# A change to a kernel

A Trainium2 kernel in raw Bass. Each change is traced through the code before it is run; then its result is given, and at the end why.

## The inputs

From the reference program:

~~~python
kernel_name = 'mk_seq_postln_d1_jaxref_r4_5f6fe2'
~~~

The reference program's inputs, by name, type and shape:

~~~text
L0_attn_x: float32 [2, 2048, 256]
L0_attn_Wq: float32 [256, 1024]
L0_attn_Wk: float32 [256, 1024]
L0_attn_Wv: float32 [256, 1024]
L0_attn_Wproj: float32 [1024, 256]
L0_attn_q_rms_w: float32 [64]
L0_attn_k_rms_w: float32 [64]
L0_attn_omega: float32 [16]
L0_attn_u: float32 [16, 64]
L0_ffn_w1_w: float32 [1024, 256]
L0_ffn_w1_s: float32 [1024]
L0_ffn_w2_w: float32 [1024, 256]
L0_ffn_w2_s: float32 [1024]
L0_ffn_h1_w: float32 [1024, 1024]
L0_ffn_h1_s: float32 [1024]
L0_ffn_h2_w: float32 [1024, 1024]
L0_ffn_h2_s: float32 [1024]
L0_ffn_w3_w: float32 [256, 1024]
L0_ffn_w3_s: float32 [256]
~~~

## The kernel

This version passes the check below. Parts that the changes do not touch are left out, as marked.

~~~python
import concourse.bass as bass
from concourse import mybir
from contextlib import ExitStack
F32 = mybir.dt.float32
F32R = mybir.dt.float32r
ACT = mybir.ActivationFunctionType
ALU = mybir.AluOpType
AX = mybir.AxisListType
B, T, C = 2, 2048, 256
H, D = 16, 64
HID = 1024
P = 128
TT = T // P
KC = C // P
QB = 512
NQB = T // QB
TQ = QB // P
NEG = -1.0e30
EPS_RMS, EPS_U, EPS_LN = 1e-5, 1e-6, 1e-5
CQ, CK, CG, CV = 0, D, 2 * D, 2 * D + 1
WCOLS = 3 * D + 2
ONE = WCOLS - 1
R_BIAS, R_SHIFT = D, 96
EXT = R_SHIFT + 1
UNITS = [(qb, kt) for qb in range(NQB) for kt in range(TQ * (qb + 1))]
MAXES = [(qt, kc) for qt in range(TT) for kc in range(qt // TQ + 1)]
NU, NM = len(UNITS), len(MAXES)
LAG = 2
ER = 4
HR, LR = 4, 2
LEAD = 4
PARTS = 4
TP = TT // PARTS
NPJ = TT // 2
NTR = 2 * NQB + NQB
NYM = TQ
NXT = TT // 2
PAIRS = H // 2
WPC = C + 2
OUTS = NQB * NYM
SOFTPLUS_PARTS = 7
GATE_PARTS = SOFTPLUS_PARTS + 2
GATE = 23
WP_MADE = 2
GP_CONSTANTS = 19 + H + 2
BEFORE = 2 * NU
MX_BEFORE, SP_BEFORE = 5 * NU, 8 * NU
def block_end(qb):
    return sum(1 for q, _ in UNITS if q <= qb)
def group_end(qb):
    return sum(1 for qt, _ in MAXES if qt // TQ <= qb)
def segment_steps(main, turned, projected, more, new_x):
    extra = []
    if turned:
        extra += [(0.0, ("bias",))] + [(0.04 + 0.04 * c, ("values in", c)) for c in range(PARTS)]
        extra += [(0.01 + 0.03 * i, ("turn", i)) for i in range(2 * NQB)]
        last_turn = 0.01 + 0.03 * (2 * NQB - 1)
        for v, (qt, kc) in enumerate(MAXES):
            qb = qt // TQ
            at = max(0.10 + 0.84 * v / (NM - 1), 0.01 + 0.03 * (2 * qb + 1) + 0.02)
            extra.append((at, ("max", v)))
            if v + 1 == group_end(qb):
                extra.append((at, ("negmax", qb)))
                extra.append((max(at + 0.03, last_turn + 0.02 + 0.001 * qb), ("shift", qb)))
    if new_x:
        extra += [(-1.0, ("new x", j)) for j in range(NXT)]
    if projected:
        extra += [(0.26 + 0.025 * j, ("project", j)) for j in range(NPJ)]
        extra += [(0.47 + 0.02 * c, ("square", c)) for c in range(PARTS)]
        extra += [(0.57, ("sumsq",))] + [(0.58 + 0.03 * c, ("power", c)) for c in range(PARTS)]
        extra += [(0.71, ("gate a", 0)), (0.72, ("gate a", 1)), (0.73, ("gate exp",)),
                  (0.74, ("gate b", 0)), (0.76, ("gate b", 1))]
        extra += [(0.78 + 0.022 * i, ("gate c", i)) for i in range(GATE_PARTS)]
    if more:
        extra += [(0.60, ("weights",))]
    if main:
        extra += [(0.02, ("output weights",))]
    extra.sort(key=lambda e: e[0])
    length = [min(TQ, TQ * (qb + 1) - kt) for qb, kt in UNITS]
    steps, done, outs = [], 0, []
    def tile(name, u):
        if u < NU if main else u >= NU:
            steps.append((name, u % NU, False if main else True))
        elif main and turned:
            steps.append((name, u - NU, True))
    if not main:
        steps = [step for _, step in extra]
        if not turned:
            return steps
    for u in range(LEAD if main else NU, NU + LEAD):
        tile("scores", u)
        tile("split", u - 1)
        qb, kt = UNITS[(u - LAG) % NU]
        tile("values", u - LAG)
        if main and u - LAG < NU and kt == TQ * (qb + 1) - 1:
            steps.append(("split output", qb))
            outs += [(u + 1 + i // 2, ("out", qb, i)) for i in range(NYM)]
        done += length[u % NU]
        while outs and outs[0][0] <= u:
            steps.append(outs.pop(0)[1])
        while main and extra and (extra[0][0] * sum(length) <= done or u == NU - 1):
            steps.append(extra.pop(0)[1])
    assert not outs
    return steps
def attention(nc, x, wq, wk, wv, wproj, q_rms_w, k_rms_w, omega, u, sum_dram):
    ctx = ExitStack()
    with ctx:
        def sb(name, shape, dt=F32):
            return ctx.enter_context(nc.sbuf_tensor(name, shape, dt))
        def pb(name):
            return ctx.enter_context(nc.psum_tensor(name, [P, 512], F32))
        def sem(name):
            return ctx.enter_context(nc.semaphore(name))
        ident_r = sb("ident_r", [P, P], F32R)
        ident = ident_r.bitcast(F32)
        mask_kq = sb("mask_kq", [P, P], F32R)
        mask_qk = sb("mask_qk", [P, P], F32R)
        acc = sb("acc", [P, TT, C])
        xt_hi = sb("xt_hi", [P, KC, T], F32R)
        xt_lo = sb("xt_lo", [P, KC, T], F32R)
        w_in = sb("w_in", [P, KC, WCOLS])
        w_hi = sb("w_hi", [P, KC, WCOLS], F32R)
        w_lo = sb("w_lo", [P, KC, WCOLS], F32R)
        wg_tmp = sb("wg_tmp", [P, KC, D])
        raw = sb("raw", [P, TT, WCOLS])
        values = [sb(f"values{i}", [P, TT, 2 * D], F32R) for i in range(2)]
        value0_lo = [sb(f"value0_lo{i}", [P, TT], F32R) for i in range(2)]
        x_rows = [sb(f"x_rows{i}", [P, 2, C]) for i in range(2)]
        k_tok = sb("k_tok", [P, TT, EXT])
        q_tok = sb("q_tok", [P, TT, EXT])
        k_split = [sb(f"k_split{i}", [P, T], F32R) for i in range(2)]
        q_twice = [sb(f"q_twice{i}", [P, T], F32R) for i in range(2)]
        k_ext = [sb(f"k_ext{i}", [P, T], F32R) for i in range(2)]
        q_ext = [sb(f"q_ext{i}", [P, T], F32R) for i in range(2)]
        q_max = sb("q_max", [P, T], F32R)
        bias = [sb(f"bias{i}", [P, TT, NQB]) for i in range(2)]
        away = sb("away", [P, TT, NQB])
        key_no = sb("key_no", [P, TT])
        exps = sb("exps", [P, ER, QB])
        p_hi = sb("probs_hi", [P, HR, QB], F32R)
        p_lo = sb("probs_lo", [P, LR, QB], F32R)
        yt_hi = sb("yt_hi", [P, QB], F32R)
        yt_lo = sb("yt_lo", [P, QB], F32R)
        recip = sb("recip", [P, TQ])
        mask_f = exps[:, 2, 0:2 * P].rearrange("p (a q) -> p a q", a=2)
        ident_f = exps[:, 3, 0:P]
        wp_in = sb("wp_in", [P, WPC])
        wp_hi = sb("wp_hi", [P, WPC], F32R)
        wp_lo = sb("wp_lo", [P, WPC], F32R)
        sumsq = sb("sumsq", [P, 2, TT])
        mean_sq = sb("mean_sq", [P, 2, TT])
        rs = sb("rs", [P, 2, TT])
        power = sb("power", [P, 2 * TT])
        g = sb("g", [P, 10, TT])
        c_hi = sb("c_hi", [P, TT], F32R)
        jc_hi = sb("jc_hi", [P, TT], F32R)
        maxes = sb("maxes", [P, TT, NQB])
        neg_max = sb("neg_max", [P, TT], F32R)
        omega_eff = sb("omega_eff", [P, H])
        slopes = sb("slopes", [P, H])
        u_gate = sb("u_gate", [P, H, D])
        u_norm = sb("u_norm", [P, 2, H])
        half = sb("half", [P, H])
        one = sb("one", [P, KC])
        qk_w = sb("qk_w", [P, D])
        rms_in = wg_tmp
        ps_s = [pb(f"ps_s{i}") for i in range(2)]
        ps_m = [pb(f"ps_m{i}") for i in range(2)]
        ps_v = pb("ps_v")
        ps_p = pb("ps_p")
        ps_t = pb("ps_t")
        ps_y = pb("ps_y")
        s_par = sem("s_par")
        s_cg = sem("s_cg")
        s_cv = sem("s_cv")
        s_ce = sem("s_ce")
        s_pw = sem("s_pw")
        s_const = sem("s_const")
        x_in = sem("x_in")
        xr_in = [sem(f"xr_in{i}") for i in range(2)]
        w_load = sem("w_load")
        v_in = sem("v_in")
        bias_done = sem("bias_done")
        wg_t = sem("wg_t")
        wg_done = sem("wg_done")
        w_done = sem("w_done")
        wp_load = sem("wp_load")
        wp_done = sem("wp_done")
        pj_full = sem("pj_full")
        pj_free = sem("pj_free")
        sq_done = sem("sq_done")
        ss_part = sem("ss_part")
        ms_done = sem("ms_done")
        rs_done = sem("rs_done")
        nrm = sem("nrm")
        gate = sem("gate")
        gate_e = sem("gate_e")
        tok_done = sem("tok_done")
        tr_full = sem("tr_full")
        tr_free = sem("tr_free")
        qk_hi = sem("qk_hi")
        dup = [[sem(f"dup{i}{qb}") for qb in range(NQB)] for i in range(2)]
        mx_full = sem("mx_full")
        mx_free = sem("mx_free")
        nm_done = sem("nm_done")
        st_full = sem("st_full")
        ex_done = sem("ex_done")
        pv_done = sem("pv_done")
        sp_done = sem("sp_done")
        yh_done = sem("yh_done")
        yl_done = sem("yl_done")
        vh_done = sem("vh_done")
        ym_full = sem("ym_full")
        ym_free = sem("ym_free")
        yt_done = sem("yt_done")
        sum_out = sem("sum_out")
        recip_done = sem("recip_done")
        class Segment:
            def __init__(self, main, turned, projected, h_projected, w, h_w, slot, pair=-1, h_next=None, ym=0, new_x=False, batch=0):
                self.main, self.turned, self.projected, self.h_projected = main, turned, projected, h_projected
                self.w, self.h_w, self.slot, self.other = w, h_w, slot, 1 - slot
                self.pair, self.h_next, self.ym, self.new_x = pair, h_next, ym, new_x
                self.ym_last = ym - NXT if new_x else ym
                self.batch = batch
                self.steps = segment_steps(main is not None, turned is not None, projected is not None,
                                           w is not None, new_x)
            def attended(self, ahead):
                return (self.turned, self.other, self.pair + self.slot) if ahead else (self.main, self.slot, self.pair)
        def over_heads(eng, begin, segment, end):
            begin()
            segment(Segment(None, None, 0, 0, 1, 1, 1))
            segment(Segment(None, 0, 1, 1, 2, 2, 1))
            def pair_of(first, hp, batch):
                g = 2 * (first + hp)
                ym = NXT * (batch + 1) + OUTS * g
                h = 2 * hp
                segment(Segment(g, g + 1, g + 2, h + 2, g + 3, h + 3, 0, first + hp, h + 1, ym, batch=batch))
                return g, h, ym
            for batch in range(B):
                first = batch * PAIRS
                with eng.Fori(0, PAIRS - 2) as hp:
                    g, h, ym = pair_of(first, hp, batch)
                    segment(Segment(g + 1, g + 2, g + 3, h + 3, g + 4, h + 4, 1, first + hp, h + 2, ym + OUTS, batch=batch))
                hp = PAIRS - 2
                g, h, ym = pair_of(first, hp, batch)
                more = batch + 1 < B
                segment(Segment(g + 1, g + 2, g + 3, h + 3, g + 4 if more else None, 0, 1, first + hp, h + 2, ym + OUTS, batch=batch))
                pair = first + PAIRS - 1
                g, h, ym = g + 2, h + 2, ym + 2 * OUTS
                if more:
                    segment(Segment(g, g + 1, g + 2, 0, g + 3, 1, 0, pair, h + 1, ym + NXT, new_x=True, batch=batch))
                    segment(Segment(g + 1, g + 2, g + 3, 1, g + 4, 2, 1, pair, 0, ym + NXT + OUTS, batch=batch))
                else:
                    segment(Segment(g, g + 1, None, 0, None, 0, 0, pair, h + 1, ym, batch=batch))
                    segment(Segment(g + 1, None, None, 0, None, 0, 1, pair, None, ym + OUTS, batch=batch))
                end(batch)
        block = ctx.enter_context(nc.Block())
        @block.sync
        def _(sp):
            for w, src in ((rms_in[:, 0, :], q_rms_w), (rms_in[:, 1, :], k_rms_w), (omega_eff[:], omega),
                           (u_gate[:].rearrange("p h d -> p (h d)"), u.rearrange("h d -> (h d)"))):
                sp.dma_start(w, src.partition_broadcast(P)).then_inc(s_par, 16)
            def load_weights(n, h):
                sp.wait_ge(w_done, 2 * n + 1)
                for dst, src in ((CQ, wq), (CK, wk), (CV, wv)):
                    sp.dma_start(w_in[:, :, dst:dst + D],
                                 src[:, bass.ds(h * D, D)].rearrange("(k p) d -> p k d", p=P)).then_inc(w_load, 16)
            def load_x_rows(batch, ym, j):
                if j >= 2:
                    sp.wait_ge(ym_full, 1 + ym + j - 1)
                row = batch * T + 2 * j * P
                sp.dma_start(x_rows[j % 2][:], x[row:row + 2 * P, :].rearrange("(t p) c -> p t c", p=P)).then_inc(xr_in[j % 2], 16)
            def load_acc(batch):
                sp.dma_start(acc[:], x[batch * T:(batch + 1) * T, :].rearrange("(t p) c -> p t c", p=P)).then_inc(x_in, 16)
            def load_output_weights(h):
                sp.dma_start(wp_in[0:D, 0:C], wproj[bass.ds(h * D, D), :]).then_inc(wp_load, 16)
                sp.dma_start(wp_in[D:P - 1, 0:C], wproj[bass.ds(h * D + 1, D - 1), :]).then_inc(wp_load, 16)
            def begin():
                load_weights(0, 0)
                sp.wait_ge(s_cg, WP_MADE)
                load_output_weights(0)
                for j in range(NXT):
                    load_x_rows(0, 0, j)
                load_acc(0)
            def segment(sg):
                if sg.new_x:
                    for j in range(NXT):
                        load_x_rows(1, sg.ym_last, j)
                for qc in range(NQB):
                    if sg.turned is not None:
                        n, s = sg.turned, sg.other
                        cols = slice(qc * QB, (qc + 1) * QB)
                        sp.wait_ge(qk_hi, 2 * NQB * n + (1 + 2 * qc + 1))
                        sp.dma_start(k_split[s][0:D, cols].bitcast(F32), k_ext[s][0:D, cols].bitcast(F32)).then_inc(dup[s][qc], 16)
                        sp.wait_ge(qk_hi, 2 * NQB * n + (1 + 2 * qc + 2))
                        sp.dma_start(q_twice[s][0:D, cols].bitcast(F32), q_max[0:D, cols].bitcast(F32)).then_inc(dup[s][qc], 16)
                        sp.dma_start(q_twice[s][D:P, cols].bitcast(F32), q_max[0:D, cols].bitcast(F32)).then_inc(dup[s][qc], 16)
                    if qc == 0 and sg.h_next is not None:
                        sp.wait_ge(wp_done, 2 * sg.main + (1 + 2))
                        load_output_weights(sg.h_next)
                if sg.w is not None:
                    load_weights(sg.w, sg.h_w)
            def end(batch):
                for qb in range(NQB):
                    tiles = slice(qb * TQ, (qb + 1) * TQ)
                    sp.wait_ge(ym_free, 1 + NXT * B + OUTS * H * (batch + 1) - NYM * (NQB - 1 - qb))
                    sp.dma_start(sum_dram[batch * T + qb * QB:batch * T + (qb + 1) * QB, :].rearrange("(t p) c -> p t c", p=P),
                                 acc[:, tiles, :]).then_inc(sum_out, 16)
                sp.wait_ge(sum_out, 16 * NQB * (batch + 1))
                if batch + 1 < B:
                    load_acc(batch + 1)
            over_heads(sp, begin, segment, end)
        @block.gpsimd
        def _(gp):
            made = [0]
            def link(ins):
                made[0] += 1
                ins.then_inc(s_cg, 1)
                gp.wait_ge(s_cg, made[0])
            link(nc.gpsimd.memset(wp_in[:], 0.0))
            link(nc.gpsimd.affine_select(out=wp_in[:, C:C + 1], in_=wp_in[:, C:C + 1], compare_op=ALU.not_equal, fill=1.0,
                                        base=1 - P, pattern=[[0, 1]], channel_multiplier=1))
            assert made[0] == WP_MADE
            link(nc.gpsimd.memset(exps[:, 2:4, 0:2 * P], 0.0))
            link(nc.gpsimd.memset(k_tok[:], 0.0))
            link(nc.gpsimd.memset(q_tok[:], 0.0))
            link(nc.gpsimd.memset(raw[:], 0.0))
            link(nc.gpsimd.memset(power[:], -0.5))
            link(nc.gpsimd.memset(half[:], 0.5))
            link(nc.gpsimd.memset(one[:], 1.0))
            link(nc.gpsimd.memset(w_in[:, :, CG:CG + 1], 0.0))
            link(nc.gpsimd.memset(w_in[:, :, ONE:ONE + 1], 0.0))
            for h in range(H):
                link(nc.gpsimd.memset(slopes[:, h:h + 1], 2.0 ** (-0.5 * (h + 1))))
            link(nc.gpsimd.affine_select(out=ident_f, in_=ident_f, compare_op=ALU.not_equal, fill=1.0, base=0,
                                        pattern=[[-1, P]], channel_multiplier=1))
            link(nc.gpsimd.affine_select(out=mask_f[:, 0, :], in_=mask_f[:, 0, :], compare_op=ALU.is_ge, fill=NEG,
                                        base=0, pattern=[[1, P]], channel_multiplier=-1))
            link(nc.gpsimd.affine_select(out=mask_f[:, 1, :], in_=mask_f[:, 1, :], compare_op=ALU.is_ge, fill=NEG,
                                        base=0, pattern=[[-1, P]], channel_multiplier=1))
            link(nc.gpsimd.memset(k_tok[:, :, R_SHIFT:R_SHIFT + 1], 1.0))
            for r in range(2):
                link(nc.gpsimd.iota(q_tok[:, :, R_BIAS + r:R_BIAS + r + 1], pattern=[[-P, TT], [0, 1]], base=0,
                                   channel_multiplier=-1, allow_small_or_imprecise_dtypes=True))
            link(nc.gpsimd.memset(q_tok[:, :, R_BIAS + 2:R_BIAS + 4], 1.0))
            link(nc.gpsimd.iota(key_no[:], pattern=[[P, TT]], base=0, channel_multiplier=1,
                               allow_small_or_imprecise_dtypes=True))
            link(nc.gpsimd.iota(away[:], pattern=[[P, TT], [-QB, NQB]], base=0, channel_multiplier=1,
                               allow_small_or_imprecise_dtypes=True))
            link(nc.gpsimd.iota(raw[:].rearrange("p t c -> p (t c)")[D:D + 2, 0:T], pattern=[[0, NQB], [-1, QB]], base=0, channel_multiplier=0,
                               allow_small_or_imprecise_dtypes=True))
            assert made[0] == GP_CONSTANTS
            gp.wait_ge(s_cv, 2)
            nc.gpsimd.tensor_tensor(u_norm[:, 1, :], u_norm[:, 0, :], half[:], ALU.pow).then_inc(s_pw, 1)
            gp.sem_inc(w_done, 1)
            gp.sem_inc(wp_done, 1)
            def split_weights(n):
                gp.wait_ge(w_load, 48 * (n + 1))
                gp.wait_ge(wg_done, n + 2)
                gp.wait_ge(pj_full, NPJ * n + 1)
                nc.gpsimd.tensor_tensor(w_hi[:], w_in[:], one[:].unsqueeze(2).broadcast_to([P, KC, WCOLS]), ALU.mult).then_inc(w_done, 1)
                gp.wait_ge(w_done, 2 * n + (1 + 1))
                nc.gpsimd.tensor_tensor(w_lo[:], w_in[:], w_hi[:].bitcast(F32), ALU.subtract).then_inc(w_done, 1)
            def begin():
                split_weights(0)
            def segment(sg):
                for step in sg.steps:
                    if step[0] == "weights":
                        split_weights(sg.w)
                    if step[0] == "values in":
                        n = sg.turned
                        c = step[1]
                        tiles = slice(c * TP, (c + 1) * TP)
                        v_hi = values[sg.other][:, tiles, 0:D]
                        gp.wait_ge(pj_free, NPJ * n + (1 + NPJ))
                        gp.wait_ge(pv_done, NU * n + (BEFORE - NU))
                        nc.gpsimd.tensor_tensor(v_hi, raw[:, tiles, CV:CV + D],
                                                one[:, 0:1].unsqueeze(2).broadcast_to([P, TP, D]), ALU.mult).then_inc(vh_done, 1)
                        gp.wait_ge(vh_done, PARTS * n + (c + 1))
                        nc.gpsimd.tensor_tensor(value0_lo[sg.other][:, tiles], raw[:, tiles, CV],
                                                v_hi[:, :, 0].bitcast(F32), ALU.subtract)
                        nc.gpsimd.tensor_tensor(values[sg.other][:, tiles, D:2 * D - 1], raw[:, tiles, CV + 1:CV + D],
                                                v_hi[:, :, 1:D].bitcast(F32), ALU.subtract).then_inc(v_in, 1)
                    if step[0] == "square":
                        n = sg.projected
                        gp.wait_ge(pj_free, NPJ * n + (1 + NPJ))
                        if sg.turned is not None:
                            gp.wait_ge(tr_free, NTR * sg.turned + (1 + 2 * NQB))
                        tiles = slice(step[1] * TP, (step[1] + 1) * TP)
                        nc.gpsimd.tensor_tensor(k_tok[:, tiles, 0:D], raw[:, tiles, CK:CK + D], raw[:, tiles, CK:CK + D], ALU.mult)
                        nc.gpsimd.tensor_tensor(q_tok[:, tiles, 0:D], raw[:, tiles, CQ:CQ + D], raw[:, tiles, CQ:CQ + D],
                                                ALU.mult).then_inc(sq_done, 1)
                    if step[0] == "power":
                        n = sg.projected
                        gp.wait_ge(ms_done, n + 2)
                        cut = slice(step[1] * 2 * TP, (step[1] + 1) * 2 * TP)
                        nc.gpsimd.tensor_tensor(rs[:].rearrange("p a t -> p (a t)")[:, cut],
                                                mean_sq[:].rearrange("p a t -> p (a t)")[:, cut], power[:, cut],
                                                ALU.pow).then_inc(rs_done, 1)
                    if step[0] == "output weights":
                        gp.wait_ge(wp_load, 32 * (sg.main + 1))
                        gp.wait_ge(ym_full, sg.ym_last + 1)
                        nc.gpsimd.tensor_tensor(wp_hi[:], wp_in[:], one[:, 0:1].broadcast_to([P, WPC]), ALU.mult).then_inc(wp_done, 1)
                        gp.wait_ge(wp_done, 2 * sg.main + (1 + 1))
                        nc.gpsimd.tensor_tensor(wp_lo[:], wp_in[:], wp_hi[:].bitcast(F32), ALU.subtract).then_inc(wp_done, 1)
            over_heads(gp, begin, segment, lambda batch: None)
        @block.scalar
        def _(act):
            nc.scalar.preload_act_table(ACT.Exp)
            act.wait_ge(s_cv, 4)
            nc.scalar.activation(g[:, 1, :], g[:, 0, :], ACT.Exp).then_inc(s_ce, 1)
            act.sem_inc(pj_free, 1)
            act.sem_inc(v_in, 1)
            act.sem_inc(qk_hi, 1)
            act.sem_inc(ex_done, BEFORE)
            def turn_x(j, ym):
                act.wait_ge(ym_full, 1 + ym + j + 1)
                nc.scalar.activation(xt_hi[:, :, j * 2 * P:(j + 1) * 2 * P],
                                     ps_y[:].rearrange("p (k t) -> p k t", k=KC), ACT.Copy).then_inc(yt_done, 1)
            def begin():
                for j in range(NXT):
                    turn_x(j, 0)
            def segment(sg):
                for step in sg.steps:
                    if step[0] == "scores":
                        u_ = step[1]
                        n, slot, _ = sg.attended(step[2])
                        qb, kt = UNITS[u_]
                        off = max(0, kt - TQ * qb) * P
                        act.wait_ge(st_full, NU * n + (u_ + 1))
                        act.wait_ge(pv_done, NU * n + (BEFORE + u_ + 1 - HR))
                        nc.scalar.activation(p_hi[:, u_ % HR, off:QB], ps_s[u_ % 2][:, off:QB], ACT.Exp,
                                             bias=bias[slot][:, kt, qb:qb + 1])
                        act.wait_ge(sp_done, NU * n + (SP_BEFORE + u_ + 1 - ER))
                        nc.scalar.activation(exps[:, u_ % ER, off:QB], ps_s[u_ % 2][:, off:QB], ACT.Exp,
                                             bias=bias[slot][:, kt, qb:qb + 1]).then_inc(ex_done, 1)
                    if step[0] == "new x":
                        turn_x(step[1], sg.ym_last)
                    if step[0] == "project":
                        m, j = sg.projected, step[1]
                        act.wait_ge(pj_full, NPJ * m + (1 + j + 1))
                        if j == 0:
                            act.wait_ge(gate, GATE * m + 1)
                            act.wait_ge(v_in, PARTS * m + 1)
                        nc.scalar.activation(raw[:, 2 * j:2 * j + 2, 0:ONE],
                                             ps_p[:, 0:2 * WCOLS].rearrange("p (t c) -> p t c", t=2)[:, :, 0:ONE],
                                             ACT.Copy).then_inc(pj_free, 1)
                    if step[0] == "gate exp":
                        act.wait_ge(gate, GATE * sg.projected + (1 + 2))
                        nc.scalar.activation(g[:, 1, :], g[:, 0, :], ACT.Exp).then_inc(gate_e, 1)
                    if step[0] == "turn":
                        m, i = sg.turned, step[1]
                        cols = slice((i // 2) * QB, (i // 2 + 1) * QB)
                        dst = (k_ext[sg.other], q_max)[i % 2]
                        if i % 2 and sg.main is not None:
                            act.wait_ge(mx_full, NM * m)
                            act.wait_ge(dup[sg.slot][i // 2], 48 * (sg.pair + 1))
                        act.wait_ge(tr_full, NTR * m + (1 + i + 1))
                        nc.scalar.activation(dst[0:EXT, cols], ps_t[0:EXT, :], ACT.Copy).then_inc(qk_hi, 1)
                    if step[0] == "split output":
                        qb = step[1]
                        act.wait_ge(pv_done, NU * sg.main + (BEFORE + block_end(qb)))
                        act.wait_ge(ym_full, 1 + (sg.ym + NYM * qb if qb else sg.ym_last))
                        nc.scalar.activation(yt_hi[:], ps_v[:], ACT.Copy).then_inc(yh_done, 1)
            over_heads(act, begin, segment, lambda batch: None)
        @block.vector
        def _(dve):
            def softplus(link, x_ap, out_ap, part):
                e, s, z, p, r = (g[:, i, :] for i in (1, 2, 3, 4, 5))
                if part == 0:
                    link(nc.vector.tensor_scalar(s, e, 2.0, None, ALU.add))
                    link(nc.vector.reciprocal(r, s))
                if part == 1:
                    link(nc.vector.tensor_tensor(s, e, r, ALU.mult))
                    link(nc.vector.tensor_tensor(z, s, s, ALU.mult))
                if part == 2:
                    link(nc.vector.tensor_scalar(p, z, 1.0 / 15, None, ALU.mult))
                for k in {2: (13,), 3: (11, 9), 4: (7, 5), 5: (3,)}.get(part, ()):
                    link(nc.vector.scalar_tensor_tensor(p, p, 1.0 / k, z, ALU.add, ALU.mult))
                if part == 5:
                    link(nc.vector.scalar_tensor_tensor(p, p, 1.0, s, ALU.add, ALU.mult))
                if part == 6:
                    link(nc.vector.tensor_scalar(r, x_ap, 0.0, None, ALU.max))
                    link(nc.vector.scalar_tensor_tensor(out_ap, p, 2.0, r, ALU.mult, ALU.add))
            count = [0]
            def link(ins):
                count[0] += 1
                ins.then_inc(s_cv, 1)
                dve.wait_ge(s_cv, count[0])
            dve.wait_ge(s_par, 64)
            dve.wait_ge(s_cg, GP_CONSTANTS)
            link(nc.vector.tensor_tensor(exps[:, 0:2, :].rearrange("p a (h d) -> p (a h) d", d=D), u_gate[:], u_gate[:], ALU.mult))
            link(nc.vector.tensor_reduce(u_norm[:, 0, :], exps[:, 0:2, :].rearrange("p a (h d) -> p (a h) d", d=D), AX.X, ALU.add))
            link(nc.vector.tensor_scalar(g[:, 6, :], omega_eff[:], 0.0, None, ALU.add))
            link(nc.vector.scalar_tensor_tensor(g[:, 0, :], g[:, 6, :], -1.0, g[:, 6, :], ALU.mult, ALU.min))
            dve.wait_ge(s_ce, 1)
            for part in range(SOFTPLUS_PARTS):
                softplus(link, g[:, 6, :], g[:, 7, :], part)
            link(nc.vector.tensor_tensor(omega_eff[:], g[:, 7, :], slopes[:], ALU.mult))
            dve.wait_ge(s_pw, 1)
            link(nc.vector.tensor_scalar(u_norm[:, 0, :], u_norm[:, 1, :], EPS_U, None, ALU.max))
            link(nc.vector.reciprocal(u_norm[:, 1, :], u_norm[:, 0, :]))
            link(nc.vector.tensor_tensor(u_gate[:], u_gate[:], u_norm[:, 1, :].unsqueeze(2).broadcast_to([P, H, D]), ALU.mult))
            link(nc.vector.tensor_scalar(rms_in[:, 1, :], rms_in[:, 1, :], D ** -0.5, None, ALU.mult))
            link(nc.vector.tensor_tensor(u_gate[:], u_gate[:], rms_in[:, 1:2, :].broadcast_to([P, H, D]), ALU.mult))
            link(nc.vector.tensor_tensor(qk_w[:], rms_in[:, 0, :], rms_in[:, 1, :], ALU.mult))
            nc.vector.tensor_copy(ident_r[:], ident_f)
            nc.vector.tensor_copy(mask_kq[:], mask_f[:, 0, :])
            nc.vector.tensor_copy(mask_qk[:], mask_f[:, 1, :])
            rows = raw[:].rearrange("p t c -> p (t c)")[:, 0:T]
            for i in range(2):
                link(nc.vector.tensor_copy(q_ext[i][D:P, :], q_tok[D:P, :, R_BIAS + 4:R_BIAS + 5].broadcast_to([D, TT, P])))
                link(nc.vector.tensor_copy(q_ext[i][D:D + 2, :], rows[D:D + 2, :]))
            for i in range(2):
                link(nc.vector.tensor_copy(values[i][:, :, 2 * D - 1:2 * D], q_tok[:, :, R_BIAS + 2:R_BIAS + 3]))
            nc.vector.memset(mean_sq[:], 1.0).then_inc(s_const, 1)
            dve.sem_inc(wg_done, 1)
            dve.sem_inc(ms_done, 1)
            dve.sem_inc(gate, 1)
            dve.sem_inc(tr_free, 1)
            dve.sem_inc(mx_free, MX_BEFORE)
            dve.sem_inc(nm_done, 1)
            dve.sem_inc(ym_free, 1)
            dve.sem_inc(nrm, 1)
# ... lines 525 to 527 left out
            def turn_x(j, yt):
                dve.wait_ge(yt_done, yt + j + 1)
                cols = slice(j * 2 * P, (j + 1) * 2 * P)
                nc.vector.tensor_tensor(xt_lo[:, :, cols], ps_y[:].rearrange("p (k t) -> p k t", k=KC),
                                        xt_hi[:, :, cols].bitcast(F32), ALU.subtract).then_inc(ym_free, 1)
            def gate_weights(n, h):
                dve.wait_ge(w_load, 48 * (n + 1))
                dve.wait_ge(wg_done, n + 1)
                nc.vector.tensor_tensor(wg_tmp[:], w_in[:, :, CK:CK + D],
                                        u_gate[:, bass.ds(h, 1), :].broadcast_to([P, KC, D]), ALU.mult).then_inc(wg_t, 1)
                dve.wait_ge(wg_t, n + 1)
                nc.vector.tensor_reduce(w_in[:, :, CG:CG + 1], wg_tmp[:], AX.X, ALU.add).then_inc(wg_done, 1)
            def begin():
                gate_weights(0, 0)
                for j in range(NXT):
                    turn_x(j, 0)
            def segment(sg):
                m, s = sg.turned, sg.other
                gcount = [0]
                def glink(ins):
                    gcount[0] += 1
                    ins.then_inc(gate, 1)
                    dve.wait_ge(gate, GATE * sg.projected + (1 + gcount[0]))
                for step in sg.steps:
# ... lines 552 to 555 left out
                    if step[0] == "split":
                        u_ = step[1]
                        n, _, _ = sg.attended(step[2])
                        qb, kt = UNITS[u_]
                        off = max(0, kt - TQ * qb) * P
                        dve.wait_ge(ex_done, NU * n + (BEFORE + u_ + 1))
                        dve.wait_ge(pv_done, NU * n + (BEFORE + u_ + 1 - LR))
                        nc.vector.tensor_tensor(p_lo[:, u_ % LR, off:QB], exps[:, u_ % ER, off:QB], p_hi[:, u_ % HR, off:QB].bitcast(F32),
                                                ALU.subtract).then_inc(sp_done, 1)
                    if step[0] == "bias":
# ... lines 566 to 575 left out
                    if step == ("gate a", 0):
                        dve.wait_ge(rs_done, PARTS * (sg.projected + 1))
                        glink(nc.vector.tensor_tensor(g[:, 6, :], raw[:, :, CG], rs[:, 0, :], ALU.mult))
                        glink(nc.vector.scalar_tensor_tensor(g[:, 0, :], g[:, 6, :], -1.0, g[:, 6, :], ALU.mult, ALU.min))
                    if step == ("gate a", 1):
                        glink(nc.vector.tensor_tensor(q_tok[:, :, 0:D], raw[:, :, CQ:CQ + D],
                                                      rs[:, 1, :].unsqueeze(2).broadcast_to([P, TT, D]), ALU.mult))
                    if step == ("gate b", 0):
                        glink(nc.vector.tensor_tensor(k_tok[:, :, 0:D], raw[:, :, CK:CK + D],
                                                      rs[:, 0, :].unsqueeze(2).broadcast_to([P, TT, D]), ALU.mult))
                    if step == ("gate b", 1):
# ... lines 587 to 602 left out
                    if step[0] == "turn":
# ... lines 604 to 607 left out
                        nc.vector.tensor_tensor(dst, ps_t[0:D, :], hi[0:D, cols].bitcast(F32), ALU.subtract).then_inc(tr_free, 1)
                    if step[0] == "max":
                        v = step[1]
                        qt, kc = MAXES[v]
                        width = min(QB, (qt + 1) * P - kc * QB)
                        dve.wait_ge(mx_full, NM * m + (v + 1))
                        if v == 0:
                            dve.wait_ge(nm_done, NQB * m + 1)
                        nc.vector.tensor_reduce(maxes[:, qt, kc:kc + 1], ps_m[v % 2][:, 0:width], AX.X, ALU.max).then_inc(mx_free, 1)
                    if step[0] == "negmax":
                        qb = step[1]
                        dve.wait_ge(mx_free, NM * m + (MX_BEFORE + group_end(qb)))
                        nc.vector.tensor_reduce(neg_max[:, qb * TQ:(qb + 1) * TQ], maxes[:, qb * TQ:(qb + 1) * TQ, 0:qb + 1],
                                                AX.X, ALU.max, negate=True).then_inc(nm_done, 1)
                    if step[0] == "shift":
                        qb = step[1]
# ... lines 624 to 629 left out
                    if step[0] == "out":
                        qb, i = step[1], step[2]
                        if qb == 0 and i == 0:
                            dve.wait_ge(x_in, 16 * (sg.batch + 1))
                        dve.wait_ge(ym_full, sg.ym + (1 + NYM * qb + i + 1))
                        nc.vector.reciprocal(recip[:, i:i + 1], ps_y[:, C:C + 1]).then_inc(recip_done, 1)
                        dve.wait_ge(recip_done, NQB * NYM * sg.main + (NYM * qb + i + 1))
                        row = acc[:, qb * TQ + i, :]
                        nc.vector.scalar_tensor_tensor(row, ps_y[:, 0:C], recip[:, i:i + 1], row, ALU.mult,
# ... lines 639 to 641 left out
        def _(pe):
# ... lines 643 to 647 left out
            def turn_x(j, ym, batch):
                pe.wait_ge(xr_in[j % 2], 16 * (NXT // 2 * batch + j // 2 + 1))
                pe.wait_ge(ym_free, 1 + ym + j)
                for k in range(KC):
                    for t in range(2):
                        last = nc.tensor.transpose(ps_y[:, (2 * k + t) * P:(2 * k + t + 1) * P],
                                                   x_rows[j % 2][:, t, k * P:(k + 1) * P], ident[:])
                last.then_inc(ym_full, 1)
            def begin():
                for j in range(NXT):
                    turn_x(j, 0, 0)
            def split_product(out, pairs):
                terms = [(a, c) for (ah, al), (ch, cl) in pairs for a, c in ((ah, ch), (ah, cl), (al, ch))]
                for i, (a, c) in enumerate(terms):
                    last = nc.tensor.matmul(out, a, c, start=i == 0, stop=i == len(terms) - 1)
                return last
            def segment(sg):
                m, s = sg.turned, sg.other
                for step in sg.steps:
                    if step[0] == "new x":
                        turn_x(step[1], sg.ym_last, 1)
                    if step[0] == "scores":
# ... lines 670 to 672 left out
                        diag = kt >= TQ * qb
                        off = max(0, kt - TQ * qb) * P
                        if kt == 0:
                            pe.wait_ge(tr_free, NTR * n + (1 + 2 * NQB + qb + 1))
# ... lines 677 to 689 left out
                    if step[0] == "values":
                        u_ = step[1]
                        n, second, _ = sg.attended(step[2])
                        qb, kt = UNITS[u_]
                        off = max(0, kt - TQ * qb) * P
                        pe.wait_ge(sp_done, NU * n + (SP_BEFORE + u_ + 1))
                        if kt == 0:
                            pe.wait_ge(yl_done, NQB * n + (1 + qb))
                        last = kt == TQ * (qb + 1) - 1
                        for k, part in enumerate((p_hi[:, u_ % HR, off:QB], p_lo[:, u_ % LR, off:QB])):
                            nc.tensor.matmul(ps_v[:, off:QB], values[second][:, kt, :], part, start=kt == 0 and k == 0,
                                             stop=last, skip_group_check=True)
                        nc.tensor.matmul(ps_v[0:1, off:QB], value0_lo[second][:, kt:kt + 1], p_hi[:, u_ % HR, off:QB],
                                         start=False, stop=last, skip_group_check=True).then_inc(pv_done, 1)
                    if step[0] == "project":
# ... lines 705 to 717 left out
                    if step[0] == "turn":
# ... lines 719 to 725 left out
                        last.then_inc(tr_full, 1)
                    if step[0] == "max":
                        v = step[1]
                        qt, kc = MAXES[v]
# ... lines 730 to 748 left out
                    if step[0] == "out":
                        qb, i = step[1], step[2]
                        pe.wait_ge(ym_free, sg.ym + (1 + NYM * qb + i))
                        if i == 0:
                            pe.wait_ge(yl_done, NQB * sg.main + (1 + qb + 1))
# ... lines 754 to 758 left out
NTOK = 512
NBLK = B * T // NTOK
OC = HID // P
NT = NTOK // P
STAGES = 4
AR = 4
def split_sum(nc, out, pairs):
    terms = [(a, c) for (ah, al), (ch, cl) in pairs for a, c in ((ah, ch), (ah, cl), (al, ch))]
    for i, (a, c) in enumerate(terms):
        last = nc.tensor.matmul(out, a, c, start=i == 0, stop=i == len(terms) - 1)
    return last
def stage_target(item, half, table):
    hi, lo, row, narrow = table[item]
    if narrow:
        cut = slice((row + 2 * half) * P, (row + 2 * half + 2) * P)
        return [w[:, :, cut].rearrange("p k (o c) -> p o k c", o=2) for w in (hi, lo)]
    return [w[:, 4 * half:4 * half + 4, row * P:(row + 1) * P] for w in (hi, lo)]
def ffn_up(nc, sum_dram, x1_dram, w1_w, w1_s, w2_w, w2_s, h1_w, h1_s, a_dram):
    ctx = ExitStack()
    with ctx:
        def sb(name, shape, dt=F32):
            return ctx.enter_context(nc.sbuf_tensor(name, shape, dt))
        def pb(name):
            return ctx.enter_context(nc.psum_tensor(name, [P, 512], F32))
        def sem(name):
            return ctx.enter_context(nc.semaphore(name))
# ... lines 785 to 831 left out
        NW = 2 * len(table)
        FIRST = 8
        assert NW == FIRST + 2 * OC
        def over_blocks(eng, first_x, body):
            first_x(0)
            body(0, True, True)
            with eng.Fori(1, NBLK - 1) as i:
                body(i, True, False)
            body(NBLK - 1, False, False)
        block = ctx.enter_context(nc.Block())
        def load_x(sp, i):
            rows = sum_dram[bass.ds(i * NTOK, NTOK), :].rearrange("(t p) c -> p t c", p=P)
            if not isinstance(i, int) or i > 0:
                sp.wait_ge(x1_out, 16 * i)
            sp.dma_start(x_tok[:], rows).then_inc(x_load, 16)
        def store_x1(sp, i):
            rows = x1_dram[bass.ds(i * NTOK, NTOK), :].rearrange("(t p) c -> p t c", p=P)
            sp.wait_ge(xt_full, 2 * (i + 1))
            sp.dma_start(rows, x_tok[:]).then_inc(x1_out, 16)
        def sp_body(i, more, first):
            sp = nc.sync
            if more:
                load_x(sp, i + 1)
            for o in range(OC):
                if more and o == 3:
                    store_x1(sp, i + 1)
                sp.wait_ge(gelu_done, 2 + OC * i + o + 1)
                sp.dma_start(a_dram[o * P:(o + 1) * P, bass.ds(i * NTOK, NTOK)], gelu[:, o % AR, :]).then_inc(stored[o % AR], 16)
# ... lines 860 to 882 left out
            def root(i):
                gp.wait_ge(var_done, i + 1)
                nc.gpsimd.tensor_tensor(rs[:, 1, :], rs[:, 0, :], power[:], ALU.pow).then_inc(rs_done, 1)
            def body(i, more, first):
                if more:
                    root(i + 1)
# ... lines 889 to 894 left out
            def weights(r):
                act.wait_ge(wt_full, r + 1)
                out = stage_target(r // 2, r % 2, table)[0]
                src = ps_t[r % 2][:].rearrange("p (o k c) -> p o k c", o=2, k=2) if table[r // 2][3] \
                    else ps_t[r % 2][:].rearrange("p (k c) -> p k c", k=4)
                nc.scalar.activation(out, src, ACT.Copy).then_inc(wt_hi, 1)
            for r in range(FIRST):
                weights(r)
            def turn_x(i):
                for e in range(2):
                    act.wait_ge(xt_full, 2 * i + e + 1)
                    nc.scalar.activation(x_hi[:, :, 2 * e * P:2 * (e + 1) * P],
                                         ps_t[e][:].rearrange("p (k t) -> p k t", k=KC), ACT.Copy).then_inc(xt_hi, 1)
# ... lines 908 to 930 left out
            def weights(r):
                dve.wait_ge(wt_hi, r + 1)
                hi, lo = stage_target(r // 2, r % 2, table)
                src = ps_t[r % 2][:].rearrange("p (o k c) -> p o k c", o=2, k=2) if table[r // 2][3] \
                    else ps_t[r % 2][:].rearrange("p (k c) -> p k c", k=4)
                nc.vector.tensor_tensor(lo, src, hi.bitcast(F32), ALU.subtract).then_inc(wt_free, 1)
# ... lines 937 to 956 left out
            def first_x(i):
                normalise_x(i)
                turn_x(i)
            def turn_x(i):
                for e in range(2):
                    dve.wait_ge(xt_hi, 2 * i + e + 1)
                    cut = slice(2 * e * P, 2 * (e + 1) * P)
                    nc.vector.tensor_tensor(x_lo[:, :, cut], ps_t[e][:].rearrange("p (k t) -> p k t", k=KC),
                                            x_hi[:, :, cut].bitcast(F32), ALU.subtract).then_inc(xt_free, 1)
# ... lines 966 to 984 left out
            def weights(r):
                pe.wait_ge(staged[(r // 2) % STAGES], 16 * (r // 2 // STAGES + 1))
                if r >= 2:
                    pe.wait_ge(wt_free, r - 1)
                for q in range(4):
                    last = nc.tensor.transpose(ps_t[r % 2][:, q * P:(q + 1) * P],
                                               stage[(r // 2) % STAGES][:, (4 * (r % 2) + q) * P:(4 * (r % 2) + q + 1) * P], ident[:])
                last.then_inc(wt_full, 1)
# ... lines 993 to 995 left out
            def turn_x(i):
                pe.wait_ge(ln_done, i + 1)
                for e in range(2):
                    pe.wait_ge(xt_free, 2 * i + e + 1)
                    for k in range(KC):
                        for t in range(2):
                            last = nc.tensor.transpose(ps_t[e][:, (2 * k + t) * P:(2 * k + t + 1) * P],
                                                       x_tok[:, 2 * e + t, k * P:(k + 1) * P], ident[:])
                    last.then_inc(xt_full, 1)
# ... lines 1005 to 1031 left out
def ffn_down(nc, a_dram, x1_dram, h2_w, h2_s, w3_w, w3_s, out):
    ctx = ExitStack()
    with ctx:
        def sb(name, shape, dt=F32):
            return ctx.enter_context(nc.sbuf_tensor(name, shape, dt))
        def pb(name):
            return ctx.enter_context(nc.psum_tensor(name, [P, 512], F32))
        def sem(name):
            return ctx.enter_context(nc.semaphore(name))
# ... lines 1041 to 1083 left out
        NW = 2 * len(table)
        def over_blocks(eng, split_a, body):
            split_a(0)
            body(0, True, True)
            with eng.Fori(1, NBLK - 1) as i:
                body(i, True, False)
            body(NBLK - 1, False, False)
        def weights_at(o):
            return range(2 * (o + 1), NW if o == OC - 1 else 2 * (o + 2))
        block = ctx.enter_context(nc.Block())
        def load_a(sp, i):
            sp.dma_start(a_in[:], a_dram[:, bass.ds(i * NTOK, NTOK)].rearrange("(k p) n -> p k n", p=P)).then_inc(a_load, 16)
        def sp_body(i, more, first):
            sp = nc.sync
            sp.wait_ge(sum_done, 1 + NT * i)
            sp.dma_start(x_tok[:], x1_dram[bass.ds(i * NTOK, NTOK), :].rearrange("(t p) c -> p t c", p=P)).then_inc(x_load, 16)
            if more:
                sp.wait_ge(alo_done, 1 + OC * (i + 1))
                load_a(sp, i + 1)
            sp.wait_ge(ln_done, i + 1)
            sp.dma_start(out[bass.ds(i * NTOK, NTOK), :].rearrange("(t p) c -> p t c", p=P), y[:]).then_inc(out_done, 16)
        @block.sync
        def _(sp):
            sp.dma_start(scale[:], h2_s.rearrange("(o p) -> p o", p=P), allow_slow_non_contiguous=True).then_inc(par, 16)
            sp.dma_start(scale_out[:], w3_s.partition_broadcast(P)).then_inc(par, 16)
            for i, (w, cut) in enumerate(rows):
                if i >= 2:
                    sp.wait_ge(wt_full, 2 * (i - 1))
                sp.dma_start(stage[i % 2][:], w[cut, :]).then_inc(staged[i % 2], 16)
                if i == 1:
                    load_a(sp, 0)
            over_blocks(sp, lambda i: None, sp_body)
            sp.wait_ge(out_done, 1 + 16 * NBLK)
        @block.gpsimd
        def _(gp):
            nc.gpsimd.memset(power[:], -0.5)
            nc.gpsimd.memset(ident[:], 0.0).then_inc(made, 1)
            gp.wait_ge(made, 1)
            nc.gpsimd.affine_select(out=ident[:], in_=ident[:], compare_op=ALU.not_equal, fill=1.0, base=0,
                                    pattern=[[-1, P]], channel_multiplier=1).then_inc(made, 1)
            def body(i, more, first):
                gp.wait_ge(var_done, i + 1)
                nc.gpsimd.tensor_tensor(rs[:, 1, :], rs[:, 0, :], power[:], ALU.pow).then_inc(rs_done, 1)
            over_blocks(gp, lambda i: None, body)
# ... lines 1128 to 1131 left out
            def weights(r):
                act.wait_ge(wt_full, r + 1)
                nc.scalar.activation(stage_target(r // 2, r % 2, table)[0], ps_t[r % 2][:].rearrange("p (k c) -> p k c", k=4),
                                     ACT.Copy).then_inc(wt_hi, 1)
# ... lines 1136 to 1138 left out
            def split_a(i):
                act.wait_ge(a_load, 16 * (i + 1))
                for k in range(OC):
                    if k == 0:
                        act.wait_ge(l3_full, 1 + OC * i)
                    nc.scalar.activation(a_hi[:, k, :], a_in[:, k, :], ACT.Copy).then_inc(ahi_done, 1)
# ... lines 1145 to 1165 left out
            def weights(r):
                dve.wait_ge(wt_hi, r + 1)
                hi, lo = stage_target(r // 2, r % 2, table)
                nc.vector.tensor_tensor(lo, ps_t[r % 2][:].rearrange("p (k c) -> p k c", k=4), hi.bitcast(F32),
                                        ALU.subtract).then_inc(wt_free, 1)
# ... lines 1171 to 1173 left out
            def split_a(i):
                for k in range(OC):
                    dve.wait_ge(ahi_done, OC * i + k + 1)
                    nc.vector.tensor_tensor(a_lo[:, k, :], a_in[:, k, :], a_hi[:, k, :].bitcast(F32), ALU.subtract).then_inc(alo_done, 1)
# ... lines 1178 to 1214 left out
            def weights(r):
                pe.wait_ge(staged[(r // 2) % 2], 16 * (r // 4 + 1))
                if r >= 2:
                    pe.wait_ge(wt_free, r - 1)
                for q in range(4):
                    last = nc.tensor.transpose(ps_t[r % 2][:, q * P:(q + 1) * P],
                                               stage[(r // 2) % 2][:, (4 * (r % 2) + q) * P:(4 * (r % 2) + q + 1) * P], ident[:])
                last.then_inc(wt_full, 1)
# ... lines 1223 to 1252 left out
def program(nc, a, out):
    attended = nc.dram_tensor("attended", (B * T, C), F32, kind="Internal").ap()
    x1 = nc.dram_tensor("x1", (B * T, C), F32, kind="Internal").ap()
    hidden = nc.dram_tensor("hidden", (HID, B * T), F32, kind="Internal").ap()
    attention(nc, a["L0_attn_x"], a["L0_attn_Wq"], a["L0_attn_Wk"], a["L0_attn_Wv"], a["L0_attn_Wproj"],
              a["L0_attn_q_rms_w"], a["L0_attn_k_rms_w"], a["L0_attn_omega"], a["L0_attn_u"], attended)
    ffn_up(nc, attended, x1, a["L0_ffn_w1_w"], a["L0_ffn_w1_s"], a["L0_ffn_w2_w"], a["L0_ffn_w2_s"], a["L0_ffn_h1_w"],
           a["L0_ffn_h1_s"], hidden)
    ffn_down(nc, hidden, x1, a["L0_ffn_h2_w"], a["L0_ffn_h2_s"], a["L0_ffn_w3_w"], a["L0_ffn_w3_s"], out)
SHAPES = {"L0_attn_x": (B * T, C), "L0_attn_Wq": (C, H * D), "L0_attn_Wk": (C, H * D), "L0_attn_Wv": (C, H * D),
# ... lines 1263 to 1266 left out
def kernel(**inputs):
# ... lines 1268 to 1273 left out
    for name, shape in SHAPES.items():
        a = _np.ascontiguousarray(inputs[name]).reshape(shape)
        arrays[f"in_{name}_dram"] = a
        aps[name] = nc.dram_tensor(f"in_{name}_dram", a.shape, _mybir.dt.from_np(a.dtype), kind="ExternalInput").ap()
    out = nc.dram_tensor("out_0_dram", (B * T, C), _mybir.dt.float32, kind="ExternalOutput").ap()
# ... lines 1279 to 1282 left out
~~~

## The check

Each version is built for the chip and then run in the instruction-level simulator with its race detector on. The run must end, and the outputs must be finite and agree with the reference within bounds. A version can fail by a data race, a semaphore race, a deadlock, NaN or inf, wrong values, a read of memory that it has not written, or a refusal by the build. The simulator fills memory that was never written with NaN and refuses most reads of bytes that still belong to an earlier tile.

## Change 1, to the kernel above

~~~diff
--- before.py
+++ after.py
@@ -25,10 +25,10 @@
 UNITS = [(qb, kt) for qb in range(NQB) for kt in range(TQ * (qb + 1))]
 MAXES = [(qt, kc) for qt in range(TT) for kc in range(qt // TQ + 1)]
 NU, NM = len(UNITS), len(MAXES)
-LAG = 2
-ER = 4
-HR, LR = 4, 2
-LEAD = 4
+LAG = 3
+ER = 2
+HR, LR = 4, 4
+LEAD = 7
 PARTS = 4
 TP = TT // PARTS
 NPJ = TT // 2
@@ -42,7 +42,7 @@
 GATE_PARTS = SOFTPLUS_PARTS + 2
 GATE = 23
 WP_MADE = 2
-GP_CONSTANTS = 19 + H + 2
+GP_CONSTANTS = 18 + H + 2
 BEFORE = 2 * NU
 MX_BEFORE, SP_BEFORE = 5 * NU, 8 * NU
 def block_end(qb):
@@ -94,7 +94,7 @@
         tile("values", u - LAG)
         if main and u - LAG < NU and kt == TQ * (qb + 1) - 1:
             steps.append(("split output", qb))
-            outs += [(u + 1 + i // 2, ("out", qb, i)) for i in range(NYM)]
+            outs += [(u + 1 + i, ("out", qb, i)) for i in range(NYM)]
         done += length[u % NU]
         while outs and outs[0][0] <= u:
             steps.append(outs.pop(0)[1])
@@ -142,8 +142,9 @@
         yt_hi = sb("yt_hi", [P, QB], F32R)
         yt_lo = sb("yt_lo", [P, QB], F32R)
         recip = sb("recip", [P, TQ])
-        mask_f = exps[:, 2, 0:2 * P].rearrange("p (a q) -> p a q", a=2)
-        ident_f = exps[:, 3, 0:P]
+        spare = raw[:].rearrange("p t c -> p (t c)")[:, T:T + 3 * P]
+        mask_f = spare[:, 0:2 * P].rearrange("p (a q) -> p a q", a=2)
+        ident_f = spare[:, 2 * P:3 * P]
         wp_in = sb("wp_in", [P, WPC])
         wp_hi = sb("wp_hi", [P, WPC], F32R)
         wp_lo = sb("wp_lo", [P, WPC], F32R)
@@ -321,7 +322,6 @@
             link(nc.gpsimd.affine_select(out=wp_in[:, C:C + 1], in_=wp_in[:, C:C + 1], compare_op=ALU.not_equal, fill=1.0,
                                         base=1 - P, pattern=[[0, 1]], channel_multiplier=1))
             assert made[0] == WP_MADE
-            link(nc.gpsimd.memset(exps[:, 2:4, 0:2 * P], 0.0))
             link(nc.gpsimd.memset(k_tok[:], 0.0))
             link(nc.gpsimd.memset(q_tok[:], 0.0))
             link(nc.gpsimd.memset(raw[:], 0.0))
~~~

### Trace

1. The diff, in order.
 - `LAG` 2→3, `LEAD` 4→7: these drive `segment_steps`, hence the scores/split/values/split output/out order on PE, ACT and DVE.
 - `ER` 4→2: `exps` slots and the ACT wait on `sp_done`. `LR` 2→4: `p_lo` slots and the DVE wait on `pv_done`. `HR` stays 4.
 - `GP_CONSTANTS` 19→18 (+H+2): the `s_cg` count awaited by DVE.
 - `outs`: step position `u + 1 + i` in place of `u + 1 + i // 2`; touches `ps_y`, `acc`, `ym_full`, `ym_free`.
 - `mask_f`, `ident_f`: moved from `exps` slots 2 and 3 into `raw`, flat columns T to T+3P.
 - `memset(exps[:, 2:4, ...])` removed, with its link on `s_cg`.

2. Space. `exps` is 4·512·4 = 8192 B per partition before and 4096 B after; `probs_lo` goes from 4096 B to 8192 B. Net growth is zero, and `spare` is only a view.

3. Does the link count still match the constant? Two on `wp_in`; then k_tok, q_tok, raw, power, half, one and two on `w_in`, making 10; H slopes; three `affine_select`s make 13; k_tok shift row 14; two q_tok iotas 16; q_tok ones 17; key_no 18; away 19; raw iota 20. The total is 20+H = 18+H+2, so the assert holds.

4. Are the spare bytes in bounds and initialised? WCOLS = 194, so a row of `raw` has 16·194 = 3104 columns; the spare takes 2048 to 2431. `memset(raw[:], 0.0)` is linked before the `affine_select`s. The last iota writes columns 0 to 2047 on partitions 64 and 65 only, so masks and identity survive until DVE copies them.

5. Does anything left in `raw` leak later? "project" writes columns 0:ONE of each tile and leaves column 193. Flat 2133 and 2327 (tiles 10 and 11) therefore keep mask or identity values. "values in" reads CV:CV+D = 129:193, which excludes 193; the "square" and "gate" reads shown exclude it too. Lines 587 to 602 are left out. The first overwrite by ACT waits for `gate` at GATE·m+1, and DVE raises that seed after its constants. The copies of `ident_f` and the masks precede linked copies on the strict FIFO Vector queue, and those links are awaited before the seed.

6. Does `exps` need the removed memset? The first DVE op writes `exps[:, 0:2, :]` in full: 2·512 = 1024 = H·D elements. Later ACT writes `off:QB` of a slot, and split reads the same range. Nothing printed reads slot 2 or 3.

7. Ring reuse in steady state; NU = 4+8+12+16 = 40, divisible by 4 and 2. Take u = 20.
 - ACT writes `p_hi` slot 0 after `pv_done` reaches BEFORE+17, hence after values 16, its previous reader.
 - ACT writes `exps` slot 0 after `sp_done` reaches SP_BEFORE+19, hence after split 18.
 - Split 20 writes `p_lo` slot 0 after `pv_done` BEFORE+17, again after values 16.
 - On PE, values 16 stands at loop u = 19, ahead of scores 20. No cycle arises here.

8. Handover between segments. A main segment runs u = 7..46: scores 7..39 of its own and 0..6 ahead; split 6..39 and 0..5; values 4..39 and 0..3. The opening non-main segment runs u = 40..46, and `tile` admits only u ≥ 40: scores 0..6, split 0..5, values 0..3. Each tile occurs exactly once. Ahead scores 4..6 belong to qb = 1. The extras, turns and shifts included, are flushed by `u == NU - 1`, or come first in the non-main case, so their producers stand earlier.

9. Is every "split output" still emitted? The condition is `if main and u - LAG < NU and kt == TQ * (qb + 1) - 1`, with `qb, kt = UNITS[(u - LAG) % NU]`. UNITS 0..3 are (0,0)..(0,3), and UNITS[4] is (1,0). In a main segment the first trip has u = 7, so u-LAG = 4, unit (1,0). Block 0 ends at unit 3, which would need u = 6, outside the range. It appears at u = 43, where u-LAG = 43 is not below NU. In the opening segment `main` is False. So ("split output", 0) is never produced, and the four ("out", 0, i) entries appended with it vanish. Earlier, LEAD-LAG = 2, and unit 3 came at u = 5, inside the loop.

10. Who waits for block 0? At u = 7 of the first main segment (n = 0), PE issues values 4 with kt = 0 and qb = 1:
 `pe.wait_ge(yl_done, NQB * n + (1 + qb))`, which needs 2. The printed formula for the first block needs 1, the seed. The increment of `yl_done` and its seed are in left-out lines, so independent counters are worth testing.
 - The split output for qb = 1 on ACT comes at unit 11, u = 14. It first waits `pv_done` ≥ BEFORE + block_end(1) = BEFORE+12, and needs values 4..11.
 - It also waits `ym_full` ≥ 1 + sg.ym + NYM. For this segment ym = NXT = 8, so the target is 13. The x turns supply eight, and the four `out` steps of block 0 that should supply the rest are absent.
 - PE's out (1,0) waits `ym_free` ≥ 8+1+4 = 13. The seed of 1 and eight x turns give 9.
 Even if `yl_done` had a generous seed, the `ym_full` and `ym_free` waits would stay short by four.

11. Can a later step supply the missing counts? The out steps of qb = 1 lie behind these same waits on ACT and PE. Sync's `end` waits for `ym_free` at the full number of outputs, also unreachable. Every engine is in order, so PE stops at values 4 for good; DVE and ACT fill their rings and stop after it.

12. Does the build or an assert stop it earlier? `assert not outs`: the last block ends at unit 39, u = 42, with outs at 43, 44, 45 and 46; the loop reaches 46 and pops all of them. Blocks 1 and 2 drain earlier. No shape or operand changed illegally.

13. Weighing. Memory, link count, ring waits and the `raw` alias show no fault on printed lines. The lead of LEAD-LAG = 4 tiles swallows the whole first query block, so its output steps are never scheduled. The stop is certain on every schedule and comes in the first main segment, before any output exists. The forecast is a hang.

Verdict before the run: it deadlocks (chance of passing: 2 in 100).

### Result

The version deadlocked.

~~~text
DeadlockException: Deadlock detected!
simulate(): machine quiescent with 13 timeline(s) still parked — deadlock:
  Core 0: PE waits for DVE, DVE waits for ACT, ACT waits for PE.
  The program has branches, so an instruction said to be still to come may never run.
  Core 0: PE is stuck at I-12144 (Matmult, kernel.py:700): yl_done (Sem146) is 1 and must be >= 2. DVE I-6421 (TensorTensor, kernel.py:629) would add 1, but comes 40 instructions after I-6337, where DVE is stuck; 35 more instructions would add to it.
  Core 0: DVE is stuck at I-6337 (TensorTensor, kernel.py:608): qk_hi (Sem129) is 9 and must be >= 10. ACT I-1787 (Activation, kernel.py:459) would add 1, but ACT is stuck at it; 87 more instructions would add to it.
  Core 0: ACT is stuck at I-1787 (Activation, kernel.py:459): tr_full (Sem127) is 13 and must be >= 14. PE I-12162 (Matmult, kernel.py:725) would add 1, but comes 8 instructions after I-12144, where PE is stuck; 131 more instructions would add to it.
  Cor
~~~

## Trying a fix

Steps 9 and 10 found it: PE's `yl_done` wait at kernel.py:700 stays at 1 below 2, and the DVE and ACT lines follow. `LEAD - LAG` must be at most 3, yet `u + 1 + i` needs 4 for block 3, so `LEAD` becomes 6 and that tail is capped.

~~~diff
--- before.py
+++ after.py
@@ -29,5 +29,5 @@
 ER = 2
 HR, LR = 4, 4
-LEAD = 7
+LEAD = 6
 PARTS = 4
 TP = TT // PARTS
@@ -95,5 +95,5 @@
         if main and u - LAG < NU and kt == TQ * (qb + 1) - 1:
             steps.append(("split output", qb))
-            outs += [(u + 1 + i, ("out", qb, i)) for i in range(NYM)]
+            outs += [(min(u + 1 + i, NU + LEAD - 1), ("out", qb, i)) for i in range(NYM)]
         done += length[u % NU]
         while outs and outs[0][0] <= u:
~~~

A main segment now opens at u = 6 with values 3, so block 0's split output comes before values 4 and its outs fall at 7 to 10. Block 3 ends at u = 42; its outs fall at 43, 44, 45 and 45, so the assert holds. Ring waits still name earlier steps, and no space is added. The risk is a left-out wait that depends on the longer lead, or a race the stop hid. Chance of passing: 90 in 100.

The patched version passed the check.

The run confirms that block 0's output steps were the missing ones and that every wait is now met in the simulator; the patched version was not run on a chip. The patch cures the fault. It gives up one tile of the new lead and, in block 3, the gap before the last out. Emitting block 0's split output and outs specially in a segment with `LEAD = 7` is another place, which was not tried. Neither hunk was run alone.

## Why change 1 failed

The deciding rule is in the code: a block gets its output steps only in a trip of its own main segment, so that segment must begin no later than the trip that handles values 3. That asks for LEAD ≤ 3 + LAG. Before the change the lead of 4 was below 3 + 2 = 5, which protected these lines.

A chip would hang too, because its engines would wait on the same counts.

The trace in hindsight. Step 9 decided it, but its sentence "It appears at u = 43, where u-LAG = 43" has a wrong index: unit 3 comes again at u = 46, where `u - LAG` is 43, and at u = 43 it is 40. The guard `u - LAG < NU` is false at u = 46 too, so the conclusion of the step stands. The result confirms step 10's need of 2 on `yl_done` against a seed of 1, which rested on left-out lines.

Step 11 is false in "DVE and ACT fill their rings and stop after it". Both stop at turn 0 of head 1, ACT on `tr_full` 13 against 14 and DVE on `qk_hi` 9 against 10, among the extra steps that follow the tile steps of u = 7.

The `ym_full` and `ym_free` shortfall of four in step 10 recounts correctly, but PE and ACT stopped before those waits. It has the same cause and is absent from the patched version. That version keeps the `raw` alias, the link count and the ring sizes, so its pass settles steps 3 to 7 for the check.

To carry over. When a software pipeline's lead and lag change, compute the first and last loop index of the steady segment and check that each block's closing step falls inside it; here unit 3 needed 3 + LAG to be at least LEAD.
